# A change to a kernel

A Trainium2 kernel in Tile. Each change is traced through the code before it is run; then its result is given, and at the end why.

## The inputs

From the reference program:

~~~python
kernel_name = 'mk_conv_preact_d2_conv_nhwc64_970ad4'
~~~

The reference program's inputs, by name, type and shape:

~~~text
x: float32 [1, 512, 512, 64]
L0_conv_src_mask: int32 [1, 512]
L0_conv_norm_scale: float32 [64]
L0_conv_norm_bias: float32 [64]
L0_conv_Wl: float32 [64, 128]
L0_conv_bl: float32 [128]
L0_conv_Wr: float32 [64, 128]
L0_conv_br: float32 [128]
L0_conv_Wlg: float32 [64, 128]
L0_conv_blg: float32 [128]
L0_conv_Wrg: float32 [64, 128]
L0_conv_brg: float32 [128]
L0_conv_Wog: float32 [64, 128]
L0_conv_bog: float32 [128]
L0_conv_out_norm_scale: float32 [128]
L0_conv_out_norm_bias: float32 [128]
L0_conv_Wo: float32 [128, 64]
L0_conv_bo: float32 [64]
L1_conv_src_mask: int32 [1, 512]
L1_conv_norm_scale: float32 [64]
L1_conv_norm_bias: float32 [64]
L1_conv_Wl: float32 [64, 128]
L1_conv_bl: float32 [128]
L1_conv_Wr: float32 [64, 128]
L1_conv_br: float32 [128]
L1_conv_Wlg: float32 [64, 128]
L1_conv_blg: float32 [128]
L1_conv_Wrg: float32 [64, 128]
L1_conv_brg: float32 [128]
L1_conv_Wog: float32 [64, 128]
L1_conv_bog: float32 [128]
L1_conv_out_norm_scale: float32 [128]
L1_conv_out_norm_bias: float32 [128]
L1_conv_Wo: float32 [128, 64]
L1_conv_bo: float32 [64]
~~~

## The kernel

This version passes the check below.

~~~python
from contextlib import ExitStack
import concourse.bass as bass
import concourse.tile as tile
from concourse import mybir
from concourse._compat import with_exitstack
from concourse.masks import make_identity
F32 = mybir.dt.float32
I32 = mybir.dt.int32
AF = mybir.ActivationFunctionType
ALU = mybir.AluOpType
AX = mybir.AxisListType
PSUM = bass.MemoryType.PSUM
DRAM = bass.MemoryType.DRAM
P = 128
WIN = 4
NEAR = 2 * WIN + 1
S = 64
JC = 128
JW = 16
JU = 8
JQ = 4
NU = JC // JU
HB = 8
HA = 16
NA = 3
NB = 32
GN_EPS = 1e-5
LN_EPS = 1e-6
_NAMES = [
    "src_mask", "norm_scale", "norm_bias", "Wl", "bl", "Wr", "br", "Wlg", "blg", "Wrg", "brg",
    "Wog", "bog", "out_norm_scale", "out_norm_bias", "Wo", "bo",
]
def col(v: bass.AP) -> bass.AP:
    return v.rearrange("(p o) -> p o", o=1)
def row(v: bass.AP) -> bass.AP:
    return v.rearrange("(o n) -> o n", o=1)
def mid(v: bass.AP, n: int) -> bass.AP:
    p, c = v.shape
    return v.unsqueeze(1).broadcast_to([p, n, c])
def last(v: bass.AP, n: int) -> bass.AP:
    p, c = v.shape
    return v.unsqueeze(2).broadcast_to([p, c, n])
class Block:
    def __init__(self, s: int, lo: int, hi: int):
        self.s, self.lo, self.hi, self.m = s, lo, hi, hi - lo
def row_blocks(n: int) -> list:
    step = S - 2 * WIN
    starts = list(range(0, n - S, step)) + [n - S]
    blocks, done = [], 0
    for s in starts:
        hi = S if s + S == n else S - WIN
        blocks.append(Block(s, done - s, hi))
        done = s + hi
    return sorted(blocks, key=lambda b: b.m)
@with_exitstack
def tile_two_banded_layers(
    ctx: ExitStack,
    tc: tile.TileContext,
    x: bass.AP,
    layers: list,
    out: bass.AP,
):
    nc = tc.nc
    _, L, _, D = x.shape
    H = layers[0]["Wl"].shape[1]
    x, out = x[0], out[0]
    G = D // 2
    blocks = row_blocks(L)
    LH = L // 2
    const = ctx.enter_context(tc.tile_pool(name="const", bufs=1))
    sm = ctx.enter_context(tc.tile_pool(name="sm", bufs=2))
    dram = ctx.enter_context(tc.tile_pool(name="dram", bufs=1, space=DRAM))
    ps2 = ctx.enter_context(tc.tile_pool(name="ps2", bufs=2, space=PSUM))
    first = ctx.enter_context(ExitStack())
    ps = first.enter_context(tc.tile_pool(name="ps", bufs=3, space=PSUM))
    psa = first.enter_context(tc.tile_pool(name="psa", bufs=1, space=PSUM))
    mid_x = dram.tile([L, L, D], F32, name="mid_x")
    slab = S * (S + 2 * WIN) * HA
    size = H // HA * slab
    left_of = dram.tile([len(blocks), size], F32, name="left_of")
    ident = const.tile([P, P], F32, name="ident")
    make_identity(nc, ident)
    all_ones = const.tile([P, P], F32, name="all_ones")
    nc.vector.memset(all_ones, 1.0)
    ones_row = const.tile([1, P], F32, name="ones_row")
    nc.vector.memset(ones_row, 1.0)
    same = const.tile([P, D], F32, name="same")
    nc.vector.tensor_tensor(same, ident[:, :D], ident[:, D:], ALU.add)
    pair = const.tile([P, G], F32, name="pair")
    nc.vector.tensor_reduce(pair, same.rearrange("p (g t) -> p g t", t=2), AX.X, ALU.add)
    nc.vector.tensor_scalar(
        same.rearrange("p (g t) -> p g t", t=2), last(pair, 2), 1.0 / (2.0 * L * L), None, ALU.mult
    )
    def one_bank():
        return ps.tile([P, 512], F32, tag="ps", name="bank")
    def two_banks():
        return ps2.tile([P, 1024], F32, tag="ps2", name="banks")
    def rsqrt(o: bass.AP, v: bass.AP, vec=nc.vector, e=nc.vector):
        p, n = v.shape
        t, u = (
            sm.tile([P, 3 * NB], F32, tag=f"rsqrt{i}", name="rsqrt", bufs=1)[:p, :n]
            for i in range(2)
        )
        vec.tensor_scalar(
            o.bitcast(I32), v.bitcast(I32), -0.5, float(0x5F3759DF), ALU.mult, ALU.add
        )
        e.tensor_tensor(t, o, o, ALU.mult)
        e.tensor_tensor(t, t, v, ALU.mult)
        e.tensor_scalar(u, t, -10.0 / 3.0, None, ALU.add)
        e.tensor_tensor(t, t, u, ALU.mult)
        e.tensor_scalar(t, t, 5.0, None, ALU.add)
        e.tensor_tensor(o, o, t, ALU.mult)
        e.tensor_tensor(t, o, o, ALU.mult)
        e.tensor_tensor(t, t, v, ALU.mult)
        e.tensor_scalar(t, t, -27.0 / 1024.0, 0.5625, ALU.mult, ALU.add)
        e.tensor_tensor(o, o, t, ALU.mult)
    PARTS = (
        ("right", 2 * H), ("left", 2 * H), ("gate", H), ("Wo", D), ("ob", 1), ("add", 2 * D),
        ("m", LH), ("m2", LH), ("near", NEAR * JQ),
    )
    n_pack = sum(n for _, n in PARTS)
    def views(pack: bass.AP) -> dict:
        r, at = {}, 0
        for nm, n in PARTS:
            r[nm] = pack[:, at : at + n]
            at += n
        return r
    def runs(n0: int, n1: int):
        n = n0
        while n < n1:
            r, k = divmod(n, NEAR)
            m = min(NEAR - k, n1 - n)
            yield n - n0, r, k, m
            n += m
    def strided(v: bass.AP, at: int, *dims) -> bass.AP:
        return bass.AP(tensor=v.tensor, offset=v.offset + at, ap=[list(d) for d in dims])
    def fetch_layer(i: int, w: dict, tmp) -> dict:
        def new(nm: str, shape: list, dt=F32):
            f[nm] = tmp.tile(shape, dt, name=f"{nm}_{i}")
            return f[nm]
        f = {}
        load = nc.scalar.dma_start
        new("raw", [P, 5 * H])
        new("ns", [P, 1])
        new("nb", [P, 1])
        for e in range(2):
            part = slice(e * D, (e + 1) * D)
            for n, nm in enumerate(("r", "rg", "l", "lg", "og")):
                load(f["raw"][part, n * H : (n + 1) * H], w[f"W{nm}"])
            load(f["ns"][part], col(w["norm_scale"]))
            load(f["nb"][part], col(w["norm_bias"]))
        new("brow", [1, 5 * H])
        for n, nm in enumerate(("r", "rg", "l", "lg", "og")):
            load(f["brow"][:, n * H : (n + 1) * H], row(w[f"b{nm}"]))
        load(new("osc", [H, 1]), col(w["out_norm_scale"]))
        load(new("obr", [H, 1]), col(w["out_norm_bias"]))
        load(new("wo", [H, D]), w["Wo"])
        load(new("bo", [1, D]), row(w["bo"]))
        load(new("mi", [1, L], I32), w["src_mask"])
        load(new("mq", [P, JQ], I32), w["src_mask"][0].rearrange("(q r) -> q r", r=JQ))
        nc.gpsimd.memset(new("ci", [P, JQ, NEAR], I32), 0)
        load(f["ci"][1 : P - 1], strided(w["src_mask"], JQ - WIN, (JQ, P - 2), (1, JQ), (1, NEAR)))
        m = w["src_mask"]
        for r in range(JQ):
            load(f["ci"][:1, r, WIN - r :], m[:, : NEAR - WIN + r])
            load(f["ci"][P - 1 :, r, : NEAR - 1 - r], m[:, L - NEAR + 1 + r :])
        return f
    def solve_layer(i: int, f: dict, r: dict, tmp, half: bass.AP):
        raw, brow = f["raw"], f["brow"]
        nc.vector.tensor_scalar(brow, brow, 1.0 / D, None, ALU.mult)
        hb = tmp.tile([P, P], F32, tag="hb", name=f"hb{i}")
        nc.vector.tensor_scalar(hb, half, f["nb"], None, ALU.mult)
        aug = tmp.tile([P, 5 * H], F32, tag="aug", name=f"aug{i}")
        nc.vector.tensor_scalar(aug, raw, f["ns"], None, ALU.mult)
        for nm, lo, hi in (("right", 0, 2), ("left", 2, 4), ("gate", 4, 5)):
            lo, hi = lo * H, hi * H
            pm = one_bank()[:, : hi - lo]
            nc.tensor.matmul(pm, lhsT=half, rhs=aug[:, lo:hi], start=True, stop=True)
            pb = one_bank()[:, : hi - lo]
            nc.tensor.matmul(pb, lhsT=hb, rhs=raw[:, lo:hi], start=True, stop=False)
            nc.tensor.matmul(pb, lhsT=ones_row, rhs=brow[:, lo:hi], start=False, stop=True)
            nc.vector.tensor_tensor(r[nm], aug[:, lo:hi], pm, ALU.subtract)
            nc.vector.tensor_tensor(r[nm], r[nm], pb, ALU.add)
        osc = f["osc"]
        tiny = tmp.tile([H, 1], F32, tag="tiny", name=f"tiny{i}")
        nc.vector.tensor_tensor(tiny, osc, osc, ALU.mult)
        nc.vector.tensor_scalar(tiny, tiny, 1e-37, None, ALU.is_lt)
        keep_os = tmp.tile([H, 1], F32, tag="keep_os", name=f"keep_os{i}")
        nc.vector.tensor_scalar(keep_os, tiny, -1.0, 1.0, ALU.mult, ALU.add)
        nc.vector.tensor_tensor(osc, osc, keep_os, ALU.mult)
        nc.vector.tensor_scalar(tiny, tiny, 1e-18, None, ALU.mult)
        nc.vector.tensor_tensor(osc, osc, tiny, ALU.add)
        inv = tmp.tile([H, 1], F32, tag="inv", name=f"inv{i}")
        nc.vector.reciprocal(inv, osc)
        nc.vector.tensor_tensor(r["ob"], f["obr"], inv, ALU.mult)
        nc.vector.tensor_scalar(r["Wo"], f["wo"], osc, None, ALU.mult)
        pb = one_bank()
        nc.tensor.matmul(pb[:, :D], lhsT=ones_row, rhs=f["bo"], start=True, stop=True)
        add = r["add"].rearrange("p (t c) -> p t c", c=D)
        nc.vector.tensor_copy(add[:, 0, :], pb[:, :D])
        mf = tmp.tile([1, L], F32, tag="mf", name=f"mf{i}")
        nc.vector.tensor_copy(mf, f["mi"])
        pm = one_bank()
        nc.tensor.matmul(pm[:, :L], lhsT=ones_row, rhs=mf, start=True, stop=True)
        for e in range(2):
            part = slice(e * S, (e + 1) * S)
            for o in range(2):
                to = r["m"][part].rearrange("p (c n o k) -> p o c n k", n=JC // 4, o=2, k=2)[:, o]
                of = pm[part, e * LH : (e + 1) * LH].rearrange(
                    "p (c n k o) -> p o c n k", n=JC // 4, o=2, k=2
                )[:, o]
                q = JW // 4
                nc.vector.tensor_copy(to[:, :, :q], of[:, :, JC // 4 - q :])
                nc.vector.tensor_copy(to[:, :, q:], of[:, :, : JC // 4 - q])
        nc.vector.tensor_tensor(r["m2"], r["m"], r["m"], ALU.mult)
        nc.vector.tensor_copy(r["near"].rearrange("p (r k) -> p r k", k=NEAR), f["ci"])
        mq = tmp.tile([P, JQ], F32, tag="mqf", name=f"mqf{i}")
        nc.vector.tensor_copy(mq, f["mq"])
        nc.vector.tensor_tensor(mq, mq, mq, ALU.mult)
        near = r["near"].rearrange("p (r k) -> p r k", k=NEAR)
        nc.vector.tensor_tensor(near, near, last(mq, NEAR), ALU.mult)
    def shifted(i: int, r: dict, tmp):
        add = r["add"].rearrange("p (t c) -> p t c", c=D)
        if i == 0:
            bias = tmp.tile([P, G], F32, name="bias")
            nc.vector.tensor_reduce(
                bias, add[:, 0, :].rearrange("p (g t) -> p g t", t=2), AX.X, ALU.add
            )
            nc.vector.scalar_tensor_tensor(bias, bias, 0.5, total, ALU.mult, ALU.add)
            spread(shift, bias)
        op = ALU.add if i else ALU.subtract
        nc.vector.tensor_tensor(add[:, 0, :], add[:, 0, :], shift, op)
        nc.vector.tensor_copy(add[:, 1, :], add[:, 0, :])
    def spread(o: bass.AP, v: bass.AP):
        nc.vector.tensor_copy(o.rearrange("p (g t) -> p g t", t=2), last(v, 2))
    ga = const.tile([P, D], F32, name="ga")
    gb = const.tile([P, D], F32, name="gb")
    shift = const.tile([P, D], F32, name="shift")
    total = const.tile([P, G], F32, name="total")
    fewer = const.tile([P, 2 * D], F32, name="fewer")
    def group_affine(mean: bass.AP, var: bass.AP, pool):
        ve = pool.tile([P, D], F32, name="g_ve")
        nc.vector.tensor_scalar(ve, var, GN_EPS, None, ALU.add)
        rsqrt(ga, ve)
        nc.vector.scalar_tensor_tensor(gb, mean, -1.0, ga, ALU.mult, ALU.mult)
    def input_stats():
        flat = x.rearrange("h w c -> (h w) c").rearrange("(p n) c -> p n c", p=P)
        per = L * L // P
        nt = min(128, per)
        n_t = per // nt
        with tc.tile_pool(name="gnx", bufs=3) as gx, tc.tile_pool(name="gns", bufs=1) as gs:
            st = gs.tile([P, G, n_t, 6], F32, name="gn_st")
            for t in range(n_t):
                xt = gx.tile([P, nt, D], F32, name="gn_x")
                nc.sync.dma_start(xt, flat[:, t * nt : (t + 1) * nt, :])
                for g in range(G):
                    nc.vector.bn_stats(st[:, g, t, :], xt[:, :, 2 * g : 2 * g + 2])
            mv = gs.tile([P, G, 2], F32, name="gn_mv")
            for g in range(G):
                nc.vector.bn_aggr(mv[:, g, :], st[:, g, :, :].rearrange("p t s -> p (t s)"))
            pm = one_bank()
            mean = gs.tile([P, G], F32, name="gn_mean")
            nc.vector.tensor_copy(mean, mv[:, :, 0])
            nc.tensor.matmul(pm[:, :G], lhsT=all_ones, rhs=mean, start=True, stop=True)
            tot = total
            nc.vector.tensor_scalar(tot, pm[:, :G], 1.0 / P, None, ALU.mult)
            dev = gs.tile([P, G], F32, name="gn_dev")
            nc.vector.tensor_tensor(dev, mean, tot, ALU.subtract)
            nc.vector.tensor_tensor(dev, dev, dev, ALU.mult)
            nc.vector.tensor_tensor(dev, dev, mv[:, :, 1], ALU.add)
            pv = one_bank()
            nc.tensor.matmul(pv[:, :G], lhsT=all_ones, rhs=dev, start=True, stop=True)
            var = gs.tile([P, G], F32, name="gn_var")
            nc.vector.tensor_scalar(var, pv[:, :G], 1.0 / P, None, ALU.mult)
            mc = gs.tile([P, D], F32, name="gn_mc")
            vc = gs.tile([P, D], F32, name="gn_vc")
            spread(mc, tot)
            spread(vc, var)
            group_affine(mc, vc, gs)
    pack = const.tile([P, n_pack], F32, name="pack")
    spare = dram.tile([P, n_pack], F32, name="spare")
    w = views(pack)
    class InOrder:
        def __init__(self, engine):
            self.engine = engine
        def __getattr__(self, name: str):
            f = getattr(self.engine, name)
            return lambda *a, **k: tc.keep_in_program_order(f(*a, **k))
    class en:
        tensor, vector, scalar, gpsimd, sync = map(
            InOrder, (nc.tensor, nc.vector, nc.scalar, nc.gpsimd, nc.sync)
        )
    zp = ctx.enter_context(tc.tile_pool(name="zp", bufs=12))
    class Unit:
        def __init__(self, at: int, blk: Block = None, j: int = 0, near: int = None):
            self.at, self.blk, self.j, self.near = at, blk, j, near
    def load(src: bass.AP, u: Unit):
        u.z = zp.tile([P, JU, D], F32, tag="z", name="z")
        if u.near is None:
            rows = slice(u.blk.s, u.blk.s + S)
            for e, j in enumerate((u.j, LH + u.j)):
                en.sync.dma_start(u.z[e * S : (e + 1) * S], src[rows, j : j + JU, :])
            return
        spans = [(0, u.near, u.near + JU)]
        if u.near + JU > NEAR * JQ:
            spans = [(o, u.near, u.near + JQ) for o in range(0, JU, JQ)]
        for o0, n0, n1 in spans:
            for o, r, k, m in runs(n0, n1):
                z = u.z[:, o0 + o : o0 + o + m, :].rearrange("q m c -> q (m c)")
                at, q0, q1 = r * (L + 1) + k - WIN, 0, P
                pieces = []
                if r == 0 and k < WIN:
                    q0, g = 1, min(m, WIN - k)
                    pieces = [(0, 0, g, 0), (0, g, m, at + g)]
                if r == JQ - 1 and k + m > WIN + 1:
                    q1, g = P - 1, max(0, WIN + 1 - k)
                    end = (P - 1) * JQ * (L + 1) + at
                    pieces = [(P - 1, 0, g, end), (P - 1, g, m, L * L - m)]
                en.sync.dma_start(
                    z[q0:q1],
                    strided(
                        src, (q0 * JQ * (L + 1) + at) * D, (JQ * (L + 1) * D, q1 - q0), (1, m * D)
                    ),
                )
                for q, g0, g1, a in pieces:
                    if g0 < g1:
                        en.sync.dma_start(
                            z[q : q + 1, g0 * D : g1 * D],
                            strided(src, a * D, (D, 1), (1, (g1 - g0) * D)),
                        )
    def affine(u: Unit, engine):
        engine.tensor_tensor(u.z, u.z, mid(ga, JU), ALU.mult)
        engine.tensor_tensor(u.z, u.z, mid(gb, JU), ALU.add)
    def inner_stats(u: Unit, st: bass.AP, k: int):
        en.vector.bn_stats(st[:, k, :], u.z[:, 2 * k : 2 * k + 2, :].rearrange("p t c -> p c t"))
    def inner_norm(u: Unit):
        z = u.z.rearrange("p (k t) c -> p k t c", t=2)
        m = u.mean.unsqueeze(3).broadcast_to([P, JU // 2, 2, D])
        en.gpsimd.tensor_tensor(z, z, m, ALU.subtract)
        en.gpsimd.tensor_tensor(u.z, u.z, last(u.rs, D), ALU.mult)
    def transposed(u: Unit):
        if u.near is None and u.at > NU:
            u.pt = [two_banks().rearrange("c (n x) -> c n x", n=2)[:, :, : JU // 2 * S]]
            halves = [u.pt[0][:, n] for n in range(2)]
        else:
            halves = [one_bank()[:, : JU // 2 * S] for n in range(2)]
            u.pt = [h.unsqueeze(1) for h in halves]
        for k in range(JU // 2):
            for n in range(2):
                part = slice(n * S, (n + 1) * S)
                en.tensor.transpose(
                    halves[n][:, k * S : (k + 1) * S],
                    u.z[part, 2 * k : 2 * k + 2, :].rearrange("p j c -> p (j c)"),
                    ident[part, part],
                )
    def kept(u: Unit):
        u.t = ztp.tile([P, JU // 2, P], F32, tag="zT", name="zT")
        to = u.t.rearrange("c k (n p) -> c n k p", n=2)
        for n, pt in enumerate(u.pt):
            en.scalar.activation(
                to[:, n : n + pt.shape[1]], pt.rearrange("c n (k p) -> c n k p", p=S),
                AF.Identity, bias=1.0,
            )
        if u.near is None:
            en.sync.dma_start(later[u.at], u.t)
    def place(k: int, e: int) -> int:
        return k // 2 * 4 + 2 * e + k % 2
    def projected(u: Unit, q: int, w: bass.AP):
        pr = two_banks().rearrange("p (e k h) -> p e k h", e=2, k=JQ // 2)
        for k in range(JQ // 2):
            for e in range(2):
                part = slice(e * D, (e + 1) * D)
                en.tensor.matmul(
                    pr[:, e, k, :], lhsT=u.t[part, q // 2 + k, :], rhs=w[part],
                    start=True, stop=True,
                )
        return pr
    def right(u: Unit, q: int, w: dict):
        pr = projected(u, q, w["right"]).rearrange("p e k h -> p (e k) h")
        sg = wk.tile([P, JQ, H], F32, tag="sg", name="sg", bufs=2)
        en.scalar.activation(sg, pr[:, :, H:], AF.Sigmoid)
        en.vector.tensor_tensor(
            RO[:, :, u.c + q : u.c + q + JQ, :],
            pr[:, :, :H].rearrange("p j (h t) -> p h j t", t=2),
            sg.rearrange("p j (h t) -> p h j t", t=2), ALU.mult,
        )
    def left(u: Unit, q: int, w: dict):
        n0 = u.near + q
        pr = projected(u, q, w["left"])
        sg = wk.tile([P, JQ, H], F32, tag="sg", name="sg", bufs=2)
        sl = sg.rearrange("p j h -> p (j h)").rearrange("p (s j x) -> p s j x", j=JQ, x=HA)
        sv = sl.rearrange("p s (k e) x -> p e k s x", e=2)
        for e in range(2):
            en.scalar.activation(
                sv[:, e], pr[:, e, :, H:].rearrange("p k (s x) -> p k s x", x=HA), AF.Sigmoid
            )
        near = w["near"][:, n0 : n0 + JQ].unsqueeze(1).unsqueeze(3)
        en.gpsimd.tensor_tensor(sl, sl, near.broadcast_to([P, H // HA, JQ, HA]), ALU.mult)
        for e in range(2):
            en.vector.tensor_tensor(
                sv[:, e], pr[:, e, :, :H].rearrange("p k (s x) -> p k s x", x=HA), sv[:, e],
                ALU.mult,
            )
        for o, r, k, m in runs(n0, n0 + JQ):
            for n, b in enumerate(blocks):
                q0 = b.s // JQ
                at = n * size + (r * (S + 2 * WIN + 1) + k) * HA
                en.sync.dma_start(
                    strided(
                        left_of, at, (JQ * (S + 2 * WIN + 1) * HA, S // JQ), (slab, H // HA),
                        (1, m * HA),
                    ),
                    sl[q0 : q0 + S // JQ, :, o : o + m, :].rearrange("q s j x -> q s (j x)"),
                )
    def take_left(n: int, h: int) -> bass.AP:
        A = lp.tile([P, S, HA], F32, tag="A", name="A")
        at = n * size + h * slab + WIN * HA
        for e in range(2):
            en.sync.dma_start(
                A[e * S : (e + 1) * S].rearrange("p i h -> p (i h)"),
                strided(left_of, at, ((S + 2 * WIN) * HA, S), (1, S * HA)),
            )
        return A
    def mix(c: int, A: bass.AP, h0: int):
        j0 = c % 2 * (JC - JW)
        R = RO[:, :, j0 : j0 + JC, :]
        pb = two_banks()
        ph = pb.rearrange("i (h j) -> i h j", j=JC)
        for turn in range(2):
            for h in range(HB // 2):
                for e in range(2):
                    part = slice(e * S, (e + 1) * S)
                    hh = (turn ^ e) * (HB // 2) + h
                    en.tensor.matmul(
                        ph[part, hh, :], lhsT=A[part, :, h0 % HA + hh],
                        rhs=R[part, (h0 + hh) // 2, :, hh % 2],
                        start=True, stop=True,
                    )
        q = HB // 4
        for n in range(2):
            o = R[:, h0 // 2 + n * q : h0 // 2 + (n + 1) * q]
            v = pb.rearrange("i (h t j) -> i h j t", t=2, j=JC)[:, n * q : (n + 1) * q]
            if n == 0:
                en.scalar.copy(o, v)
            else:
                en.vector.tensor_copy(o, v)
    class Out:
        def __init__(self, blk: Block, u: Unit, m: int):
            self.blk, self.at, self.j, self.c, self.m = blk, u.at, u.j, u.c, m
    def out_stats(o: Out, st: bass.AP, k: int):
        en.vector.bn_stats(
            st[:, k, :],
            RO[:, :, o.c + 2 * k : o.c + 2 * k + 2, :].rearrange("p h j t -> p h t j"),
        )
    def solve(w: dict, ins: list, outs: list, sti, sto):
        ni, no = len(ins) * JU, len(outs) * JU
        v = sm.tile([P, 3 * NB], F32, tag="var", name="var", bufs=1)[:, : ni + no]
        r = sm.tile([P, 3 * NB], F32, tag="rs", name="rs", bufs=3)[:, : ni + no]
        if ni:
            en.vector.tensor_scalar(
                v[:, :ni].rearrange("p (k t) -> p k t", t=2), sti[:, : ni // 2, 2::3],
                1.0 / D, LN_EPS, ALU.mult, ALU.add,
            )
            for n, u in enumerate(ins):
                u.rs = r[:, n * JU : (n + 1) * JU]
        if no:
            js = slice(outs[0].m, outs[0].m + no)
            vo = v[:, ni:]
            en.vector.scalar_tensor_tensor(
                vo.rearrange("p (k t) -> p k t", t=2), sto[:, :, 2::3], 1.0 / H,
                w["m2"][:, js].rearrange("p (k t) -> p k t", t=2), ALU.mult, ALU.mult,
            )
            en.vector.tensor_scalar(vo, vo, LN_EPS, None, ALU.add)
            nm = sm.tile([P, NB], F32, tag="nm", name="nm")[:, :no]
            en.vector.tensor_scalar(
                nm.rearrange("p (k t) -> p k t", t=2), sto[:, :, 1::3], -1.0, None, ALU.mult
            )
        rsqrt(r, v, en.vector, en.gpsimd)
        if no:
            ro = r[:, ni:]
            en.gpsimd.tensor_tensor(ro, ro, w["m"][:, js], ALU.mult)
            en.gpsimd.tensor_tensor(nm, nm, ro, ALU.mult)
            for n, o in enumerate(outs):
                o.rs, o.nm = ro[:, n * JU : (n + 1) * JU], nm[:, n * JU : (n + 1) * JU]
    def norm(o: Out):
        o.on = onp.tile([P, JU, H], F32, tag="on", name="on")
        for j in range(JU):
            en.scalar.activation(
                o.on[:, j, :].rearrange("p (h t) -> p h t", t=2), RO[:, :, o.c + j, :],
                AF.Identity, bias=o.nm[:, j : j + 1], scale=o.rs[:, j : j + 1],
            )
    def recall(o: Out):
        o.t = ztg.tile([P, JU // 2, P], F32, tag="zg", name="zg")
        en.sync.dma_start(o.t, later[o.at])
    def gates(o: Out, w: dict):
        b = o.blk
        n = 2 * JQ * b.m
        pgs = [one_bank()[:, :n].rearrange("h (k p) -> h k p", p=b.m) for e in range(2)]
        for e, pg in enumerate(pgs):
            part = slice(e * D, (e + 1) * D)
            en.tensor.matmul(
                pg, lhsT=w["gate"][part],
                rhs=o.t[part].rearrange("c k (e p) -> c (k e) p", e=2)[:, :, b.lo : b.hi],
                start=True, stop=True,
            )
        g = gp.tile([H, 4 * JQ * (S - WIN)], F32, tag="gate", name="gate")
        for e, pg in enumerate(pgs):
            en.scalar.activation(
                g[:, e * n : (e + 1) * n].rearrange("h (k p) -> h k p", p=b.m), pg, AF.Sigmoid
            )
        o.g = g[:, : 2 * n].rearrange("h (x n p) -> h n x p", n=2, p=b.m)
    def turned(o: Out, w: dict):
        b = o.blk
        pts = [one_bank().rearrange("h (x p) -> h x p", p=S) for n in range(2)]
        for e in range(2):
            for k in range(JQ):
                for n, pt in enumerate(pts):
                    part = slice(n * S, (n + 1) * S)
                    en.tensor.transpose(
                        pt[:, e * JQ + k, :], o.on[part, place(k, e), :], ident[part, part]
                    )
        for n, pt in enumerate(pts):
            en.vector.scalar_tensor_tensor(
                ZH[(2 * o.n + n) % len(ZH)][:, :, : b.m], pt[:, :, b.lo : b.hi], w["ob"],
                o.g[:, n], ALU.add, ALU.mult,
            )
    def rows_of(v: bass.AP, o: Out, e: int):
        b, j = o.blk, e * LH + o.j
        return v[b.s + b.lo : b.s + b.hi, j : j + JU, :].rearrange("p (k t) c -> p k (t c)", t=2)
    def fetch(src: bass.AP, o: Out, w: dict, n: int):
        o.n, o.xr = n, XR[n % len(XR)]
        for e in range(2):
            en.sync.dma_start(o.xr[e * S : e * S + o.blk.m, :, 1 : 1 + 2 * D], rows_of(src, o, e))
    def biased(o: Out, w: dict, stats: bool):
        n = S + o.blk.m
        f = o.xr[:n, :, 1 : 1 + 2 * D]
        add = fewer if stats and o.blk.m < S - WIN else w["add"]
        en.gpsimd.tensor_tensor(f, f, mid(add[:n], JU // 2), ALU.add)
    def end(dst: bass.AP, o: Out, w: dict):
        m = o.blk.m
        po = one_bank().rearrange("i (j c) -> i j c", c=D)
        for k in range(JQ):
            for e in range(2):
                for n in range(2):
                    en.tensor.matmul(
                        po[n * S : (n + 1) * S, 2 * k + e, :],
                        lhsT=ZH[(2 * o.n + n) % len(ZH)][:, e * JQ + k, :], rhs=w["Wo"],
                        start=True, stop=True,
                    )
        f = o.xr[: S + m, :, 1 : 1 + 2 * D]
        en.vector.tensor_tensor(
            f, po[: S + m].rearrange("i (k t) c -> i k (t c)", t=2), f, ALU.add
        )
        for e in range(2):
            en.sync.dma_start(rows_of(dst, o, e), o.xr[e * S : e * S + m, :, 1 : 1 + 2 * D])
    def sums(o: Out, first: bool, final: bool):
        n = S + o.blk.m
        for k in range(JU // 2):
            for t in range(2):
                en.tensor.matmul(
                    acc[t * D : (t + 1) * D], lhsT=o.xr[:n, k, 1 + t * D : 1 + (t + 1) * D],
                    rhs=o.xr[:n, k, t * (D + 1) : (t + 1) * (D + 1)],
                    start=first and k == 0, stop=final and k == JU // 2 - 1,
                )
    def layer(src: bass.AP, dst: bass.AP, w: dict, stats: bool, then=None):
        per = LH // JC
        n_chunks = len(blocks) * per
        LAG = NU + 14
        own = NU - JW // JU
        units, outs, lefts, mixes, looks, slabs = {}, {}, {}, {}, {}, {}
        free = NA * [NU - 2]
        for c in range(n_chunks):
            b, t0 = blocks[c // per], (c + 1) * NU
            for k in range(NU):
                t = c * NU + k
                units[t] = u = Unit(t, blk=b, j=c % per * JC + k * JU)
                j = k * JU if c % 2 == 0 else (JC + k * JU if k < own else JC - JW + (k - own) * JU)
                u.c = j
            for f in range(NU):
                o = outs[c * NU + LAG + f] = Out(
                    b, units[c * NU + (f + own) % NU], c % per * JC + f * JU
                )
                looks.setdefault(t0 + (8 + f if f > 3 else 10 + f // 2), []).append(o)
            step = [t0 + n for n, k in enumerate((2, 1, 2, 2, 1, 2, 1, 2, 2, 1)) for _ in range(k)]
            for n, t in enumerate(step):
                mixes.setdefault(t, []).append((c, n * HB))
            for h in range(H // HA):
                slabs.setdefault(free[-NA], []).append((c, h))
                free.append(step[(h + 1) * (HA // HB) - 1] + 1)
        for n in range(0, NEAR * JQ, JU):
            t = 3 + n // JU * 2
            lefts[t] = Unit(t, near=n)
        first_t, last_t = min(outs), max(outs)
        def inputs(t: int) -> list:
            return [d[t] for d in (units, lefts) if t in d]
        loads, affines, inners = {}, {}, {}
        count = [1, 1, 2, 1, 1, 1, 2, 1, 1, 1, 1, 0, 1, 1, 1, 0]
        ahead = {}
        done = -5 - NU
        for t in range(-7 - NU, n_chunks * NU):
            for _ in range(count[t % NU]):
                ahead[done + 7] = t
                done += 1
        for t in range(n_chunks * NU):
            for u in inputs(t):
                loads.setdefault(ahead[t] - 2, []).append(u)
                affines.setdefault(ahead[t], []).append(u)
                inners.setdefault(ahead[t] + 1, []).append((t, u))
        early = [u for t in sorted(loads) for u in loads[t] if u.near is None and u.at < 7]
        for u in early:
            load(src, u)
        yield
        A, sti, sto, then_affine = {}, {}, None, []
        for t in range(min(loads), last_t + 3):
            if then and t == max(units) + 2:
                then()
            for u in loads.get(t, []):
                if u not in early:
                    load(src, u)
            if t + 1 in outs:
                fetch(src, outs[t + 1], w, t + 1)
            for c, h in slabs.get(t, []):
                A[c, h] = take_left(c // per, h)
            if t + 2 in outs:
                recall(outs[t + 2])
            looking = []
            for o in looks.get(t, []):
                if sto is None:
                    sto = sm.tile([P, NB // 2, 6], F32, tag="sto", name="sto"), []
                st, os = sto
                n = len(os) * (JU // 2)
                looking += [(o, st[:, n : n + JU // 2, :], k) for k in range(JU // 2)]
                os.append(o)
            for v in looking[:3]:
                out_stats(*v)
            for u in affines.pop(t, []):
                affine(u, en.vector if u.at < NU + 4 else en.gpsimd)
            if t % 4 == 3 and t > NU:
                then_affine = affines.pop(t + 1, [])
            todo = []
            for at, u in inners.get(t, []):
                key = (at + 2) // 4
                if key not in sti:
                    sti[key] = sm.tile([P, 3 * NB // 4, 6], F32, tag="sti", name="sti", bufs=3), []
                st, us = sti[key]
                n = len(us) * (JU // 2)
                u.mean = st[:, n : n + JU // 2, 1::3]
                todo += [(u, st[:, n : n + JU // 2, :], k) for k in range(JU // 2)]
                us.append(u)
            if t in units:
                right(units[t], 0, w)
            for v in looking[3:5]:
                out_stats(*v)
            if t in outs:
                gates(outs[t], w)
            if t in units:
                right(units[t], JQ, w)
            if t in lefts:
                for q in range(0, min(JU, NEAR * JQ - lefts[t].near), JQ):
                    left(lefts[t], q, w)
            for u in inputs(t + 2):
                inner_norm(u)
            if t in outs:
                turned(outs[t], w)
            for u in inputs(t + 1):
                transposed(u)
                kept(u)
            if t in outs:
                biased(outs[t], w, stats)
            for v in looking[5:]:
                out_stats(*v)
            for v in todo:
                inner_stats(*v)
            if t - 1 in outs:
                end(dst, outs[t - 1], w)
            if stats and t - 2 in outs:
                sums(outs[t - 2], t - 2 == first_t, t - 2 == last_t)
            if t % 4 == 3:
                st, us = sti.pop((t + 5) // 4, (None, []))
                so, os = sto or (None, [])
                sto = None
                for u in then_affine:
                    affine(u, en.gpsimd)
                then_affine = []
                if us or os:
                    solve(w, us, os, st, so)
            if t + 1 in outs:
                norm(outs[t + 1])
            for n, (c, h0) in enumerate(mixes.get(t, [])):
                mix(c, A[c, h0 // HA], h0)
    class Slices:
        def __init__(self, t: bass.AP):
            self.t, self.at = t.rearrange("p j h -> p (j h)"), 0
        def tile(self, shape: list, dtype, name: str, tag: str = None) -> bass.AP:
            n = shape[1] * (shape[2] if len(shape) > 2 else 1)
            v = self.t[:, self.at : self.at + n]
            self.at += n
            return v.rearrange("p (i c) -> p i c", i=shape[1]) if len(shape) > 2 else v
    def mid_stats(sm):
        sums = sm.tile([P, 2], F32, tag="t_sums", name="t_sums")
        sq = sm.tile([P, D], F32, tag="t_sq", name="t_sq")
        for t, at in enumerate((0, D)):
            part, c = slice(t * D, (t + 1) * D), slice(1 - t, 1 - t + D)
            nc.vector.tensor_copy(sums[part, 0:1], acc[part, at : at + 1])
            nc.vector.tensor_tensor(sq[part], acc[part, c], ident[part, part], ALU.mult)
        nc.vector.tensor_reduce(sums[:, 1:2], sq, AX.X, ALU.add)
        rhs = sm.tile([P, 2, D], F32, tag="t_rhs", name="t_rhs")
        for i in range(2):
            nc.vector.tensor_scalar(rhs[:, i, :], same, sums[:, i : i + 1], None, ALU.mult)
        pm = one_bank()[:, : 2 * D]
        nc.tensor.matmul(
            pm, lhsT=all_ones, rhs=rhs.rearrange("p i c -> p (i c)"), start=True, stop=True
        )
        ev = sm.tile([P, 2 * D], F32, tag="t_ev", name="t_ev")
        nc.vector.tensor_copy(ev, pm)
        var = sm.tile([P, D], F32, tag="t_var", name="t_var")
        nc.vector.tensor_tensor(var, ev[:, :D], ev[:, :D], ALU.mult)
        nc.vector.tensor_tensor(var, ev[:, D:], var, ALU.subtract)
        nc.vector.tensor_scalar(var, var, 0.0, None, ALU.max)
        group_affine(ev[:, :D], var, sm)
    two = layer(mid_x, out, w, False)
    one = layer(x, mid_x, w, True, lambda: next(two))
    with tc.tile_pool(name="setup", bufs=1) as tmp:
        half = tmp.tile([P, P], F32, name="half")
        nc.vector.memset(half, 0.0)
        for e in range(2):
            nc.vector.memset(half[e * D : (e + 1) * D, e * D : (e + 1) * D], 1.0 / D)
        nothing = tmp.tile([P, S * (S + 2 * WIN) // 2], F32, name="nothing")
        nc.gpsimd.memset(nothing, 0.0)
        got = [fetch_layer(i, v, tmp) for i, v in enumerate(layers)]
        later_pack = tmp.tile([P, n_pack], F32, name="later_pack")
        for i, (f, r) in enumerate(zip(got, (w, views(later_pack)))):
            solve_layer(i, f, r, tmp, half)
        input_stats()
        next(one)
        z = left_of.rearrange("b (p n) -> (b p) n", n=S * (S + 2 * WIN) // 2)
        for n in range(0, z.shape[0], P):
            nc.scalar.dma_start(z[n : n + P], nothing[: min(P, z.shape[0] - n)])
        for i, r in enumerate((w, views(later_pack))):
            shifted(i, r, tmp)
        nc.scalar.dma_start(spare, later_pack)
        nc.vector.tensor_copy(fewer, w["add"])
        for to, m in ((fewer, S - 2 * WIN), (w["add"], S - WIN)):
            for e in range(2):
                nc.scalar.dma_start(to[e * S + m : (e + 1) * S], nothing[: S - m, : 2 * D])
    keep = ctx.enter_context(tc.tile_pool(name="keep", bufs=1))
    RO = keep.tile([P, H // 2, 2 * JC - JW, 2], F32, name="RO")
    XR = [keep.tile([P, JU // 2, 2 * D + 2], F32, name=f"XR{i}") for i in range(4)]
    for t in XR:
        nc.vector.memset(t, 0.0)
        for at in (0, 2 * D + 1):
            nc.vector.memset(t[:, :, at : at + 1], 1.0)
    ZH = [keep.tile([H, 2 * JQ, S], F32, name=f"ZH{i}") for i in range(4)]
    for t in ZH:
        nc.gpsimd.memset(t, 0.0)
    acc = psa.tile([P, 512], F32, name="acc")[:, : D + 1]
    later = dram.tile([len(blocks) * LH // JU, P, JU // 2, P], F32, name="later")
    ztp = ctx.enter_context(tc.tile_pool(name="ztp", bufs=2))
    ztg = ctx.enter_context(tc.tile_pool(name="ztg", bufs=2))
    lp = ctx.enter_context(tc.tile_pool(name="lp", bufs=NA))
    wk = ctx.enter_context(tc.tile_pool(name="wk", bufs=3))
    onp = ctx.enter_context(tc.tile_pool(name="onp", bufs=1))
    gp = ctx.enter_context(tc.tile_pool(name="gp", bufs=1))
    next(one, None)
    nc.sync.dma_start(pack, spare)
    mid_stats(Slices(onp.tile([P, JU, H], F32, tag="on", name="on")))
    first.close()
    ps = ctx.enter_context(tc.tile_pool(name="ps_all", bufs=4, space=PSUM))
    next(two, None)
_INS = ["x"] + [f"L{i}_conv_{n}" for i in range(2) for n in _NAMES]
def build(arrays):
    import concourse.bacc as _bacc
    nc = _bacc.Bacc("TRN2", target_bir_lowering=False, num_devices=1)
    aps = {}
    for name in _INS:
        a = arrays[f"in_{name}_dram"]
        aps[name] = nc.dram_tensor(
            f"in_{name}_dram", a.shape, mybir.dt.from_np(a.dtype), kind="ExternalInput"
        ).ap()
    out = nc.dram_tensor("out_0_dram", aps["x"].shape, F32, kind="ExternalOutput").ap()
    layers = [{n: aps[f"L{i}_conv_{n}"] for n in _NAMES} for i in range(2)]
    with tile.TileContext(nc) as tc:
        tile_two_banded_layers(tc, aps["x"], layers, out)
    return nc
def kernel(**inputs):
    import numpy as _np
    from concourse.bass_utils import run_bass_kernel_spmd as _run
    arrays = {f"in_{n}_dram": _np.ascontiguousarray(inputs[n]) for n in _INS}
    nc = build(arrays)
    r = _run(nc, [arrays], core_ids=[0])
    return r.results[0]["out_0_dram"]
~~~

## The check

Each version is built for the chip and then run in the instruction-level simulator with its race detector on. The run must end, and the outputs must be finite and agree with the reference within bounds. A version can fail by a data race, a semaphore race, a deadlock, NaN or inf, wrong values, a read of memory that it has not written, or a refusal by the build. The simulator fills memory that was never written with NaN and refuses most reads of bytes that still belong to an earlier tile. Tile gives a tile its slot at its first write; tiles of one tag take their slots in the order in which the code first writes them, while other ready work may be reordered; a deadlock over slots is found when the kernel is built.

## Change 1, to the kernel above

~~~diff
--- before.py
+++ after.py
@@ -569,6 +569,7 @@
         own = NU - JW // JU
         units, outs, lefts, mixes, looks, slabs = {}, {}, {}, {}, {}, {}
         free = NA * [NU - 2]
+        look = [n for n, k in zip(range(10, 25), (5, 5, 6, 3, 3, 3, 7) + 8 * (4,)) for _ in range(k)]
         for c in range(n_chunks):
             b, t0 = blocks[c // per], (c + 1) * NU
             for k in range(NU):
@@ -580,7 +581,8 @@
                 o = outs[c * NU + LAG + f] = Out(
                     b, units[c * NU + (f + own) % NU], c % per * JC + f * JU
                 )
-                looks.setdefault(t0 + (8 + f if f > 3 else 10 + f // 2), []).append(o)
+                for k in range(JU // 2):
+                    looks.setdefault(t0 + look[f * (JU // 2) + k], []).append((o, k))
             step = [t0 + n for n, k in enumerate((2, 1, 2, 2, 1, 2, 1, 2, 2, 1)) for _ in range(k)]
             for n, t in enumerate(step):
                 mixes.setdefault(t, []).append((c, n * HB))
@@ -594,9 +596,9 @@
         def inputs(t: int) -> list:
             return [d[t] for d in (units, lefts) if t in d]
         loads, affines, inners = {}, {}, {}
-        count = [1, 1, 2, 1, 1, 1, 2, 1, 1, 1, 1, 0, 1, 1, 1, 0]
+        count = [1, 1, 2, 1, 2, 1, 1, 2, 1, 1, 1, 0, 1, 1, 0, 0]
         ahead = {}
-        done = -5 - NU
+        done = -4 - NU
         for t in range(-7 - NU, n_chunks * NU):
             for _ in range(count[t % NU]):
                 ahead[done + 7] = t
@@ -624,22 +626,23 @@
             if t + 2 in outs:
                 recall(outs[t + 2])
             looking = []
-            for o in looks.get(t, []):
+            for o, k in looks.get(t, []):
                 if sto is None:
                     sto = sm.tile([P, NB // 2, 6], F32, tag="sto", name="sto"), []
                 st, os = sto
-                n = len(os) * (JU // 2)
-                looking += [(o, st[:, n : n + JU // 2, :], k) for k in range(JU // 2)]
-                os.append(o)
+                if k == 0:
+                    os.append(o)
+                n = (len(os) - 1) * (JU // 2)
+                looking.append((o, st[:, n : n + JU // 2, :], k))
             for v in looking[:3]:
                 out_stats(*v)
             for u in affines.pop(t, []):
                 affine(u, en.vector if u.at < NU + 4 else en.gpsimd)
-            if t % 4 == 3 and t > NU:
+            if t % 4 == 0 and t > NU:
                 then_affine = affines.pop(t + 1, [])
             todo = []
             for at, u in inners.get(t, []):
-                key = (at + 2) // 4
+                key = (at + 1) // 4
                 if key not in sti:
                     sti[key] = sm.tile([P, 3 * NB // 4, 6], F32, tag="sti", name="sti", bufs=3), []
                 st, us = sti[key]
@@ -675,8 +678,8 @@
                 end(dst, outs[t - 1], w)
             if stats and t - 2 in outs:
                 sums(outs[t - 2], t - 2 == first_t, t - 2 == last_t)
-            if t % 4 == 3:
-                st, us = sti.pop((t + 5) // 4, (None, []))
+            if t % 4 == 0:
+                st, us = sti.pop((t + 4) // 4, (None, []))
                 so, os = sto or (None, [])
                 sto = None
                 for u in then_affine:
@@ -750,6 +753,7 @@
         nc.vector.memset(t, 0.0)
         for at in (0, 2 * D + 1):
             nc.vector.memset(t[:, :, at : at + 1], 1.0)
+    dummy = keep.tile([P, 256], F32, name="dummy"); nc.vector.memset(dummy, 0.0)
     ZH = [keep.tile([H, 2 * JQ, S], F32, name=f"ZH{i}") for i in range(4)]
     for t in ZH:
         nc.gpsimd.memset(t, 0.0)
~~~

### Trace

1. Hunks in order.
   - (a) New list `look` in `layer`.
   - (b) `looks` now holds `(o, k)` pairs.
   - (c) `count` is rearranged and `done` starts at `-4 - NU`. This shifts the load, affine and stats steps, and touches tag `z` (12 slots).
   - (d) `sto` filling changes.
   - (e) `then_affine`, the `sti` key and the solve phase move from `t % 4 == 3` to `t % 4 == 0`. Tags `sti`, `sto`, `rs`, `nm` and `var` are involved.
   - (f) New `dummy` tile [128, 256] F32 in pool `keep`.

2. Sizes. `ci` spans P*JQ = 512 = L, D = 64, and H = 128 by the weights. LH = 256, there are 9 blocks, per = 2, n_chunks = 18, NU = 16, own = 14, LAG = 30.

3. `look`: does it cover 64 entries? 5+5+6+3+3+3+7 = 32 and 8*4 = 32, over 15 steps 10..24. Index 4f+k gives f0..f3 at 10..12, f4..f7 at 13..16, f8..f11 at 17..20 and f12..f15 at 21..24. The last mix of the chunk is at t0+9, so stats read finished columns.

4. `sto` index: `os.append(o)` at k == 0, then `n = (len(os) - 1) * 4`. A group has four outs, 16 rows, equal to NB // 2. A split unit (f1: k0 at 10, k1..3 at 11) keeps its row. Solves at t0+12, 16, 20 and 24 hold whole groups. `norm` of f runs at step t0+13+f, so f0 follows solve t0+12. Column 112 is overwritten by `right` at t0+14, after f0's norm at t0+13. This closes.

5. `ahead` by hand. From t = -23 to -1 the counts sum to 4 + 16 = 20, so `done` is 0 at t = 0 and ahead[7] = 0. Then ahead[8] = 1, [9],[10] = 2, [11] = 3, [12],[13] = 4, [14] = 5, [15] = 6, [16],[17] = 7. Earlier: [0],[1] = -9, [2] = -8, [3] = -7, [4] = -6, [5] = -4, [6] = -3.

6. Stats against solve. Key (at+1)//4: inputs 3..6 have stats at -6, -5, -3, -2, solve at 0, `inner_norm` of 3 at t = 1. Inputs 7..10 have stats 1, 2, 3, 3, solve 4, norm 5. Inputs 11..14 have stats 4, 5, 5, 6, solve 8, norm 9. Inputs 15..18 have stats 7, 8, 8, 9, solve 12, norm 13. The largest group is 4 units plus 2 lefts = 6, exactly 24 rows of `sti`. `rs` crosses one later solve, with three slots. Values stay right.

7. `dummy` takes 1 KiB per partition, is written by its memset and never read. No fault appears; the growth is small.

8. Slots of `z`: does the earlier loading fit 12? A `z` is written at step ahead-2 by `en.sync.dma_start` and freed by `transposed` at step at-1. Lefts have at = 3, 5, 7, 9, 11. Write order: u0..u6 early, l3, l5, u7, l7, u8 (12 tiles), then step 0: u9, l9, u10; step 1: u11, l11; step 2: u12, u13; step 3: u14. Release order on TensorE: u0, u1, u2, u3, l3, u4, u5, l5, u6. Allocation n needs n-12 releases. These loads therefore depend on transposes later in the code, and only the slack of the other queues allows it.

9. Before the change, u13 loads at step 3 as the 19th tile and needs release 7, u5, transposed at step 4. u14 loads at step 4, as the 20th, needing l5. After the change u13 loads at step 2 and u14 at step 3.

10. u13 at step 2 needs `transposed(u5)` of step 4. Is `kept(u4)` stuck for a `zT` slot? u3's tile is held, since `later[3]` follows u13 on sync, but l3's tile is freed by `left(l3)` in step 3. `kept(u4)` takes that slot, the `ps` banks return, and `transposed(u5)` needs only TensorE past `right(u4)`'s matmuls. This suspicion closes: u13 is loaded, and the sync queue reaches step 3.

11. u14 at step 3 is the 20th tile: 15 units and 5 lefts. It needs eight releases, the eighth being l5 at step 4. In step 4 `transposed(u5)` takes two of three `ps` banks. `transposed(l5)` needs two more, so its second half waits for `kept(u5)`, an activation on ScalarE.

12. What precedes `kept(u5)` on ScalarE? `right(u4, 0, w)` in the same step writes `sg` (bufs=2). The last `sg` tiles are those of `left(l3)` for q = 0 and 4 in step 3. They are read by `en.sync.dma_start(strided(left_of, ...), sl[...])`. Those stores come in step 3 after the `load` of u14, which is at the top of the step. `InOrder` keeps the code's order on sync and on ScalarE, so `kept(u5)` cannot pass the sigmoid.

13. The cycle: load u14 waits for l5's `z`; that waits for the second half of `transposed(l5)`; that waits for a bank from `kept(u5)`; that sits behind the sigmoid of `right(u4, 0)`; that waits for an `sg` slot; that waits for the left stores; those sit behind load u14. No other `z` can be freed instead, since TensorE's transposes come in the order of step 8.

14. Does the same method refuse the earlier version? There u13 at step 3 needs only u5, whose two banks are free after `kept(u4)` of step 3; the left stores then issue, and u14 at step 4 finds `sg` draining. u15 (21st) needs u6 at step 5, and only l5's stores of step 5 are behind it, after which `transposed(u6)` needs no new `sg`. It runs, so the difference is the one-step-earlier u14.

15. Weighing: the stats, solve and norm schedule is consistent, and indices and shapes fit. The forecast is a slot cycle over `z`, `sg` and the `ps` banks near step 3 of the first layer, fixed by queue orders and met when the kernel is built.

Verdict before the run: it deadlocks (chance of passing: 8 in 100).

### Result

The version deadlocked.

~~~text
DeadlockException: Deadlock detected!
Tile sg_1428 (needed by I-1429, InstActivation from kernel.py::288) is waiting for a slot of tag 'sg' (without tag= or offset=, a tile's tag is its name) of pool 'wk' (bufs=2); all of that tag's slots are held by sg_1350, sg_1370.
Tile bank_1456 (needed by I-1458, InstMatmult from kernel.py::288) is waiting for a slot of tag 'ps' of pool 'ps' (bufs=3); all of that tag's slots are held by bank_1441, bank_1442, bank_1455.
Tile z_1322 (needed by I-1323, InstDMACopy from kernel.py::288) is waiting for a slot of tag 'z' (without tag= or offset=, a tile's tag is its name) of pool 'zp' (bufs=12); all of that tag's slots are held by z_1068, z_1116, z_1119, z_1128, z_1147, z_1150, z_1153, z_1208, z_1211, z_1261, z_1264, z_955.
If the tiles on a line above must be live at the same time, raise bufs= for their tag or give some of them another tag.
  line 793, in kernel: nc = build(arrays)
  line 786, in build: with tile.TileContext(nc) as tc:
~~~

## Trying a fix

Step 13 found it: z_1322 is u14's load, sg_1428 the sigmoid of right(u4, 0), bank_1456 the second half of transposed(l5). The new count sets it off. Loading u14 at step 4 cures it; u17 at step 5 needs l7 likewise and moves to step 6.

~~~diff
--- before.py
+++ after.py
@@ -597,5 +597,5 @@
             return [d[t] for d in (units, lefts) if t in d]
         loads, affines, inners = {}, {}, {}
-        count = [1, 1, 2, 1, 2, 1, 1, 2, 1, 1, 1, 0, 1, 1, 0, 0]
+        count = [1, 1, 2, 1, 2, 0, 2, 1, 2, 1, 1, 0, 1, 1, 0, 0]
         ahead = {}
         done = -4 - NU
~~~

The left stores of steps 3 and 5 now precede the loads of u14 and u17. The counts still sum to 16 and `done` is still 0 at t = 0. u14's stats fall at step 7, before solve 8; those of u17 and u18 at step 9, before solve 12. No tile grows. The risk is another slot cycle in the shifted solve phase that this one hid; the other loads of the left phase recount clean. Chance of passing: 83 in 100.

The patched version passed the check.

The run bears out the cause and shows no further fault in the simulator; the patched version was not run on a chip. The patch cures the fault for the check and keeps the other hunks. It gives up the earlier loads of units 14 and 17, at those places in each round of 16 units. No run tested unit 17's move alone, so its need is not proven.

## Why change 1 failed

With 12 `z` slots, the load of the n-th tile needs release n - 12. It may stand ahead of stores on sync only if that release does not wait for those stores through another full tag. The rule follows from the code's program order, which `InOrder` keeps, and from the slot holders in the message. In the earlier kernel the stores of step 3 stood ahead of unit 14's load.

On a chip. The build stops while the instructions are being ordered, so no program exists and nothing reaches a chip.

The trace in hindsight. Steps 8 to 13 decided it, and their chain is the one in the message: 19 tiles written less 7 released leaves exactly the 12 holders. The `ahead` values, group sizes and `look` spans recount correctly.

Step 14 has one false clause: "only l5's stores of step 5 are behind it". Unit 15 loads at the top of step 4 there, so the store `later[u.at]` of unit 5, in step 4, also stands behind it on sync, as does that of unit 6 in step 5. Unit 5's store holds one `zT`. Unit 6's second bank must come from `kept` of left unit 5, which takes the `zT` slot that unit 4 leaves: unit 4's store is in step 3, ahead of unit 15's load, and `right` reads its `zT` in step 4. Unit 6's own `kept` comes after its transposes, so the earlier kernel still runs.

The results settle that step 10 was right to let unit 13 through: the message's `z` fits unit 14, and the patched version passes with unit 13 still loaded in step 2. The trace stops at unit 14. By the same count unit 17, the 23rd tile, would load in step 5 and need the second release of step 6, that of left unit 7; the failing run stopped before it could show this.

To carry over. When a schedule change moves a load earlier on an in-order queue, count which release its slot needs, and check whether that release depends, directly or through other full tags, on any instruction placed behind the load on the same queue; here these were stores. Repeat the count for each later load that the change moves.
